# A change to a kernel

A Trainium2 kernel in raw Bass. Each change is traced through the code before it is run; then its result is given, and at the end why.

## The inputs

From the reference program:

~~~python
kernel_name = 'mk_seq_preln_d1_jaxref_r8_e5b9c1'
~~~

The reference program's inputs, by name, type and shape:

~~~text
L0_attn_query: float32 [2, 1024, 128]
L0_attn_W_qkv: float32 [384, 128]
L0_attn_b_qkv: float32 [384]
L0_attn_W_out: float32 [128, 128]
L0_attn_b_out: float32 [128]
L0_attn_quantum_weights: float32 [4, 8, 8]
L0_attn_photonic_phases: float32 [16, 128]
L0_attn_entanglement_gates: float32 [3, 8, 4]
L0_attn_superposition_logits: float32 [4]
L0_ffn_gate_w: float32 [64, 128]
L0_ffn_gate_bias: float32 [64]
L0_ffn_Wg: float32 [64, 88, 128]
L0_ffn_Wu: float32 [64, 88, 128]
L0_ffn_Wd: float32 [64, 128, 88]
L0_ffn_Sg: float32 [176, 128]
L0_ffn_Su: float32 [176, 128]
L0_ffn_Sd: float32 [128, 176]
~~~

## The kernel

This version passes the check below. Parts that the changes do not touch are left out, as marked.

~~~python
from contextlib import ExitStack
import numpy as np
import concourse.bass as bass
from concourse import mybir
F32 = mybir.dt.float32
F32R = mybir.dt.float32r
U32 = mybir.dt.uint32
I32 = mybir.dt.int32
ALU = mybir.AluOpType
ACT = mybir.ActivationFunctionType
AX = mybir.AxisListType
P = 128
T, E = 2048, 128
HEADS, D, CIRC, DEPTH = 8, 16, 4, 3
CHUNK = 512
NCHUNK = T // CHUNK
S = CHUNK // P
# ... lines 18 to 21 left out
NE, NI, NG, TOPG, TOPK = 64, 88, 8, 4, 8
# ... lines 23 to 32 left out
HALVES = 2
HT = TILES // HALVES
# ... lines 35 to 40 left out
D_EARLY, D_STEP, UP_STEP = 24, 8, 4
UP_COL = NE * E
FRONT_COL = D_EARLY * E
W_COLS = UP_COL + 2 * ROWS
# ... lines 45 to 50 stand in the diff
    def __init__(self, eng, sem):
        self.eng, self.sem, self.base, self.k = eng, sem, 0, 0
    def start(self, base):
# ... lines 54 to 60 left out
    def link(self, ins):
        self.after(self.step(ins))
QUARTERS = ((0, 6), (2, 7), (1, 0), (3, 1))
def has_before(n):
    return not (isinstance(n, int) and n == 0)
# ... lines 66 to 71 left out
def build(nc, x_d, wqkv_d, bqkv_d, wout_d, bout_d, qw_d, phase_d, gates_d, logit_d,
# ... lines 73 to 81 left out
    slots_d = [dram(f"slot_rows{h}", [SLOTS, E]) for h in range(HALVES)]
    with ExitStack() as whole:
# ... lines 84 to 95 left out
        tile_col = keep("tile_col", [1, 2, HALVES * P], I32)
        groups_due = keep("groups_due", [1, HALVES, 8], U32)
        w_loaded, slots_filled = sem("w_loaded"), [sem(f"slots_filled{h}") for h in range(HALVES)]
        bank = [whole.enter_context(nc.psum_tensor(f"bank{n}", [P, 512], F32)) for n in range(8)]
# ... lines 100 to 103 left out
def attention(nc, x_rows, wqkv_d, bqkv_d, wout_d, bout_d, qw_d, phase_d, gates_d, logit_d,
              gw_d, gbias_d, v_d, k_d, q_d, y_d, wpack_d, slots_d, wall, w_loaded, x, xn2, rw,
              pos, pos8, rows8, tile_col, groups_due, slots_filled, ident, bank):
    with ExitStack() as ctx:
# ... lines 108 to 133 left out
        gates = sb("gates", [P, DEPTH, 2, 2])
# ... lines 135 to 137 left out
        maps = front(DEPTH, 3, P)
# ... lines 139 to 141 left out
        gain = sb("gain", [P, DEPTH, 2])
# ... lines 143 to 152 left out
        before = sb("before", [P, NG, NG])
        st = sb("st", [P, S, 6])
        mv = sb("mv", [P, S, 2])
        std = sb("std", [P, S])
        rstd = sb("rstd", [P, S])
        rt = sb("rt", [P, S])
        st2 = sb("st2", [P, S, 6])
        mv2 = sb("mv2", [P, S, 2])
        stdb = sb("stdb", [P, S])
        rstd2 = sb("rstd2", [P, S])
        rt2 = sb("rt2", [P, S])
        xn = front(S, E)
        xnT = front(CHUNK)
# ... lines 166 to 171 left out
        state = {(w, a): front(CHUNK) for w in "qk" for a in "xy"}
        sqr_all = front(4, CHUNK)
        sqr = {(w, a): sqr_all[:, 2 * n + m, :] for n, w in enumerate("qk") for m, a in enumerate("xy")}
        sq = sqr_all[:, 0:3, :].rearrange("p a (b d) -> p (a b) d", d=D)\
            .rearrange("p (s h) d -> p s h d", s=S)
        ctrl = {w: front(CHUNK) for w in "qk"}
        gain_t = {(w, a): front(CHUNK) for w in "qk" for a in "xy"}
        fin = {(w, a): front(CHUNK) for w, a in ("qx", "qy", "kx", "ky")}
        fin_nqy = front(CHUNK)
        kbd = sb("kbd", [P, S, HEADS, P])
# ... lines 182 to 185 left out
        mx = sb("mx", [P, 2, 16])
# ... lines 187 to 231 left out
        (x0_in, x_in, small_in, w_in, gw_in, zeroed, upper_set, tick_set, biased, map0_ready, gains_tabled,
         maps_tabled) = (sem(n) for n in (
             "x0_in", "x_in", "small_in", "w_in", "gw_in", "zeroed", "upper_set", "tick_set", "biased", "map0_ready",
             "gains_tabled", "maps_tabled"))
        slots_blank = [sem(f"slots_blank{h}") for h in range(HALVES)]
        v_stored, v_loaded = sem("v_stored"), sem("v_loaded")
        k_stored, k_loaded = sem("k_stored"), sem("k_loaded")
        q_stored, q_loaded = sem("q_stored"), sem("q_loaded")
# ... lines 240 to 243 left out
        (var1, std1, xn_ready, xT_ps, xT_ready, qkv_ps, qkv_ready, sq_ready, ss_ready, norm_ready,
         qk_ready, vsg_ready, qkT_ps, r_ready) = (sem(n) for n in (
             "var1", "std1", "xn_ready", "xT_ps", "xT_ready", "qkv_ps", "qkv_ready", "sq_ready", "ss_ready",
             "norm_ready", "qk_ready", "vsg_ready", "qkT_ps", "r_ready"))
        z_ps = {w: sem(f"z_ps_{w}") for w in "qk"}
        sqr_ready = {w: sem(f"sqr_ready_{w}") for w in "qk"}
        ctrl_ready = {w: sem(f"ctrl_ready_{w}") for w in "qk"}
        gain_ready = {w: sem(f"gain_ready_{w}") for w in "qk"}
        state_ready = {w: sem(f"state_ready_{w}") for w in "qk"}
        neg_ready, abs_ready = sem("neg_ready"), sem("abs_ready")
        (pat_ps, psq_ready, pt_ready, ptT_ps, mb_ready, mbT_ps, dm_ready, ex_ready, z_sum, rz_ready, rz_ps,
         pr_ready, am_ready, r_ps, amp_ready, mix_ps, mix_ready, y_ps, x1_ready) = (sem(n) for n in (
             "pat_ps", "psq_ready", "pt_ready", "ptT_ps", "mb_ready", "mbT_ps", "dm_ready", "ex_ready", "z_sum",
             "rz_ready", "rz_ps", "pr_ready", "am_ready", "r_ps", "amp_ready", "mix_ps", "mix_ready",
             "y_ps", "x1_ready"))
        (var2, std2, xn2_ready, xn2T_ps, xn2T_ready, lg_ps, lg_ready, el_ready) = (sem(n) for n in (
             "var2", "std2", "xn2_ready", "xn2T_ps", "xn2T_ready", "lg_ps", "lg_ready", "el_ready"))
# ... lines 261 to 273 left out
        def _(sp):
# ... lines 275 to 288 left out
            for dst, src in ((wout_in[:, :], wout_d), (bout[:, :], bout_d), (qw[:, :], qw_d),
                             (logit[:, :], logit_d), (phase[:, :], phase_d), (gates[:, :, :, :], gates_d)):
                sp.dma_start(dst, src).then_inc(small_in, 16)
            sp.dma_start(x[:, S:TILES, :], rows[:, S:TILES]).then_inc(x_in, 16)
# ... lines 293 to 301 left out
            def values_in(f):
                sp.wait_ge(v_stored, f * 16 + 16)
                sp.nop(nofuse=True)
                if not has_before(f):
                    sp.wait_ge(zeroed, 2)
                if has_before(f):
# ... lines 308 to 315 left out
            def keys_queries(f):
                kc, qc = k_d[bass.ds(f, 1)], q_d[bass.ds(f, 1)]
                def put(dst, src, done):
                    sp.dma_start(dst, src[:, :].rearrange("p (s n) -> p s n", s=S)).then_inc(done, 16)
                kv = kc.rearrange("a s c h d n -> (a c) (h d) s n")
                qv = qc.rearrange("a s c v h d n -> (a c) v (h d) s n")
                sp.wait_ge(state_ready["q"], f * 6 + 6)
# ... lines 323 to 348 stand in the diff
                sp.dma_start(yd.rearrange("a g i d n -> (a g i) (d n)"), mix[:, :]).then_inc(y_stored, 16)
                sp.wait_ge(y_stored, b * 16 + 16)
                sp.dma_start(yin[:, :, :], yd.rearrange("a g i d n -> (a i d) g n")).then_inc(y_loaded, 16)
            def stages(f=None, b=None, w=None):
                if f is not None:
                    values_out(f)
                if w is not None:
                    measured(w)
                if b is not None:
                    values_in(b)
                if f is not None:
                    keys_queries(f)
            stages(f=0)
            stages(f=1, b=0)
            for j in range(NCHUNK - 2):
                stages(f=j + 2, b=j + 1, w=j)
            measured(NCHUNK - 2)
            values_in(NCHUNK - 1)
            sp.wait_ge(k_stored, NCHUNK * 32)
            sp.wait_ge(q_stored, NCHUNK * 64)
# ... lines 369 to 383 left out
        def _(pool):
# ... lines 385 to 388 left out
            c.link(g.affine_select(out=ident[:, :], in_=ident[:, :], compare_op=ALU.not_equal, fill=1.0,
                                   base=0, pattern=[[-1, P]], channel_multiplier=1))
            c.link(g.memset(shift[:, :], 0.0))
            c.link(g.affine_select(out=shift[:, :], in_=shift[:, :], compare_op=ALU.not_equal, fill=1.0,
                                   base=-D, pattern=[[-1, P]], channel_multiplier=1))
            c.link(g.memset(own_head[:, :], 1.0))
            c.link(g.affine_select(out=own_head[:, :], in_=own_head[:, :], compare_op=ALU.is_gt, fill=0.0,
                                   base=(HEADS - 1) * D, pattern=[[0, 1]], channel_multiplier=-1))
            c.link(g.affine_select(out=stay[:, :], in_=ident[:, :], compare_op=ALU.is_ge, fill=0.0,
                                   base=-(HEADS - 1) * D, pattern=[[0, P]], channel_multiplier=1))
            c.link(g.memset(pair_sum[:, :], 1.0))
            pv = pair_sum[:, :].rearrange("p (a m) -> p a m", a=2)
            c.link(g.affine_select(out=pv, in_=pv, compare_op=ALU.is_ge, fill=0.0, base=0,
                                   pattern=[[0, 2], [-8, 16]], channel_multiplier=1))
            c.link(g.affine_select(out=pv, in_=pv, compare_op=ALU.is_gt, fill=0.0, base=8,
                                   pattern=[[0, 2], [8, 16]], channel_multiplier=-1))
            c.link(g.memset(pair_back[:, :, :], 1.0))
            c.link(g.affine_select(out=pair_back[:, :, :], in_=pair_back[:, :, :], compare_op=ALU.is_ge, fill=0.0,
                                   base=0, pattern=[[256, 4], [1, P]], channel_multiplier=-8))
            c.link(g.affine_select(out=pair_back[:, :, :], in_=pair_back[:, :, :], compare_op=ALU.is_gt, fill=0.0,
                                   base=8, pattern=[[-256, 4], [-1, P]], channel_multiplier=8))
            c.link(g.memset(circ[:, :, :], 0.0))
            cv = circ[:, :, :].rearrange("p c (q i) -> p c q i", q=4)
            for q in range(CIRC):
                c.link(g.affine_select(out=cv[:, q], in_=cv[:, q], compare_op=ALU.not_equal, fill=1.0,
                                       base=-8 * q, pattern=[[-32, 4], [-1, 8]], channel_multiplier=1))
            c.link(g.memset(before[:, :, :], 1.0))
            c.link(g.affine_select(out=before[:, :, :], in_=before[:, :, :], compare_op=ALU.is_gt, fill=0.0,
                                   base=0, pattern=[[1, NG], [-1, NG]], channel_multiplier=0))
# ... lines 418 to 422 left out
            g.memset(kbd[:, :, :, :], 0.0).then_inc(zeroed, 1)
            g.memset(pos[:, :, :], 0.0).then_inc(zeroed, 1)
            pool.wait_ge(zeroed, 3)
            def blank_slots(n):
                h, a = n // BLANKS, n % BLANKS
                blank = slots_d[h].rearrange("(a p r) e -> a p (r e)", a=BLANKS, p=P)
                g.dma_start(blank[a], pos[:, :, :].rearrange("p n e -> p (n e)")).then_inc(slots_blank[h], 16)
            c.link(g.memset(ones[:, :], 1.0))
            c.link(g.memset(upper[:, :], 1.0))
            c.link(g.affine_select(out=upper[:, :], in_=upper[:, :], compare_op=ALU.is_gt, fill=0.0,
                                   base=0, pattern=[[1, P]], channel_multiplier=-1))
            g.iota(tile_i[:, :], pattern=[[0, 1]], base=0, channel_multiplier=1).then_inc(upper_set, 1)
            g.tensor_tensor(maps[:, 0, 0, :], shift[:, :], stay[:, :], ALU.add).then_inc(map0_ready, 1)
            pool.wait_ge(gains_tabled, 2)
            def gains(f, k):
                for w in "qk":
                    pool.wait_ge(ctrl_ready[w], f * DEPTH + k + 1)
                    n = 4 + 2 * k + "qk".index(w)
                    g.tensor_tensor(tick[:, n:n + 1], tick[:, 2:3], tick[:, 2:3], ALU.add)
                    for a in range(2):
                        by, add = (first[:, a, 0:1], first[:, a, 1:2]) if k == 0 else (gain[:, k, a:a + 1], 1.0)
                        g.tensor_scalar(gain_t[w, "xy"[a]][:, :], ctrl[w][:, :], by, add, ALU.mult, ALU.add)\
                            .then_inc(gain_ready[w], 1)
            def slots_out(h):
                pool.wait_ge(slots_blank[h], 16 * BLANKS)
                pool.wait_ge(rows_ready, h + 1)
                scatter(g, h, slots_d, rows8, xn2, slots_filled)
            def bias(f):
                if not has_before(f):
                    pool.wait_ge(tables_ready, 1)
                pool.wait_ge(xn_ready, f * S + S)
                g.tensor_tensor(tick[:, 12:13], tick[:, 2:3], tick[:, 2:3], ALU.add)
                xi = x[:, bass.ds(f * S, S), :]
                g.tensor_tensor(xi, xi, bout[:, :].unsqueeze(1).to_broadcast([P, S, E]), ALU.add).then_inc(biased, 1)
            def stages(f=None, b=None, w=None):
# ... lines 458 to 468 stand in the diff
            for j in range(NCHUNK - 2):
                stages(f=j + 2, b=j + 1, w=j)
            slots_out(0)
        @block.vector
        def _(dve):
# ... lines 474 to 477 left out
            def moments(n, st, mv, rt, var):
                carry()
                for s in range(S):
                    k = c.step(v.bn_stats(st[:, s, :], x[:, bass.ds(n * S + s, 1), :].rearrange("p a e -> p (a e)")))
                c.after(k)
                carry()
                for s in range(S):
                    k = c.step(v.bn_aggr(mv[:, s, :], st[:, s, :]))
                c.after(k)
                v.tensor_scalar(rt[:, :], mv[:, :, 1], LN_EPS, None, ALU.add).then_inc(var, 1)
            def normalise(n, mv, rt, std, rstd, std_ready, dst, ready):
                dve.wait_ge(std_ready, n + 1)
                c.link(v.reciprocal(rstd[:, :], std[:, :]))
                c.link(v.tensor_tensor(rt[:, :], rt[:, :], rstd[:, :], ALU.mult))
                c.link(v.tensor_tensor(rt[:, :], rt[:, :], rstd[:, :], ALU.mult))
                c.link(v.tensor_scalar(rt[:, :], rt[:, :], -0.5, 1.5, ALU.mult, ALU.add))
                c.link(v.tensor_tensor(rstd[:, :], rstd[:, :], rt[:, :], ALU.mult))
                for s in range(S):
                    to = dst[:, n * S + s, :] if dst is xn2 else dst[:, s, :]
                    v.tensor_scalar(to, x[:, bass.ds(n * S + s, 1), :].rearrange("p a e -> p (a e)"),
                                    mv[:, s, 0:1], rstd[:, s:s + 1], ALU.subtract, ALU.mult).then_inc(ready, 1)
            def project(f):
                for s in range(S):
                    dve.wait_ge(qkv_ps, f * S + s + 1)
                    v.tensor_tensor(qkv[:, s, :, :].rearrange("p h d -> p (h d)"), bank[(3, 4, 5, 2)[s]][:, 0:3 * E],
                                    bqkv[:, :], ALU.add).then_inc(qkv_ready, 1)
            def norms(f):
                dve.wait_ge(sq_ready, f + 1)
                c.link(v.tensor_reduce(ss[:, :], sq[:, :, :, :].rearrange("p s h d -> p (s h) d"), AX.X, ALU.add))
                v.tensor_scalar(ss[:, :], ss[:, :], 1e-24, None, ALU.max).then_inc(ss_ready, 1)
            def encode(f):
                dve.wait_ge(norm_ready, f + 1)
                c.link(v.reciprocal(rn[:, :], rn[:, :]))
                rnv = rn[:, :].rearrange("p (s h) -> p s h", s=S)
                for a in range(3):
                    h0 = a * HEADS
                    part = qkv[:, :, h0:h0 + HEADS, :]
                    ins = v.tensor_tensor(part, part,
                                          rnv[:, :, h0:h0 + HEADS].unsqueeze(3).to_broadcast([P, S, HEADS, D]),
                                          ALU.mult)
                    if a < 2:
                        ins.then_inc(qk_ready, 1)
                    else:
                        c.link(ins)
            def sign_values(f):
                vals = qkv[:, :, 2 * HEADS:3 * HEADS, :]
                c.link(v.tensor_reduce(vs[:, :, :], vals.rearrange("p s h d -> p s d h"), AX.X, ALU.add))
                c.link(v.tensor_scalar(vg[:, :, :], vs[:, :, :], 0.0, 2.0, ALU.is_ge, ALU.mult))
                c.link(v.tensor_scalar(vg[:, :, :], vg[:, :, :], 1.0, None, ALU.subtract))
                if has_before(f):
                    dve.wait_ge(v_stored, f * 16)
# ... lines 529 to 544 stand in the diff
                        dst = (fin if k == DEPTH - 1 else state)[w, "xy"[a]]
                        v.tensor_tensor(dst[:, :], bank[b + (a if k else 0)][:, :], gain_t[w, "xy"[a]][:, :], ALU.mult)\
                            .then_inc(state_ready[w], 1)
            def pattern_square(b):
                dve.wait_ge(psq_ready, b + 1)
# ... lines 550 to 556 stand in the diff
            def pattern_less_max(b):
                dve.wait_ge(mbT_ps, b + 1)
                v.tensor_tensor(dm[:, :, :].rearrange("p n h -> p (n h)"), pt[:, :, :].rearrange("p n h -> p (n h)"),
                                bank[6][:, 0:256], ALU.subtract).then_inc(dm_ready, 1)
            def one_over_sum(b):
                dve.wait_ge(z_sum, b + 1)
                v.reciprocal(rz[:, :], bank[7][:, 0:256]).then_inc(rz_ready, 1)
            def probabilities(b):
                dve.wait_ge(rz_ps, b + 1)
                for g in range(4):
                    v.tensor_tensor(pr[:, 8 * g:8 * g + 8, :, :].rearrange("p n c h -> p (n c h)"),
                                    ex[:, 8 * g:8 * g + 8, :, :].rearrange("p n c h -> p (n c h)"),
                                    bank[g // 2][:, (g % 2) * 256:(g % 2) * 256 + 256], ALU.mult)\
                        .then_inc(pr_ready, 1)
            def amplitudes(b, k):
                m, bk = QUARTERS[k]
                dve.wait_ge(abs_ready, b * 4 + k + 1)
                c.link(v.tensor_scalar(amp[:, m, :], amp[:, m, :], 1e-6, 1.0, ALU.max, ALU.min))
                v.scalar_tensor_tensor(out=amp[:, m, :].bitcast(U32), in0=bank[bk][:, :].bitcast(U32),
                                       scalar=0x80000000, in1=amp[:, m, :].bitcast(U32),
                                       op0=ALU.bitwise_and, op1=ALU.bitwise_or).then_inc(amp_ready, 1)
            def residual(b):
# ... lines 579 to 581 left out
                v.tensor_tensor(xi, xi, bank[1][:, :].rearrange("p (s e) -> p s e", s=S), ALU.add)\
                    .then_inc(x1_ready, 1)
                dve.wait_ge(x1_ready, b + 1)
# ... lines 585 to 588 left out
            def scores(r):
                if not has_before(r):
# ... lines 591 to 596 left out
            def groups():
# ... lines 598 to 646 left out
            def places(h):
# ... lines 648 to 659 left out
                if h == 0:
                    for n in range(HALVES):
                        dve.wait_ge(slots_blank[n], 16 * BLANKS)
# ... lines 663 to 725 left out
            def maps_table():
                sin, cos = sc[:, 0, :], sc[:, 1, :]
                for k in range(1, DEPTH):
# ... lines 729 to 754 left out
                v.tensor_tensor(sh_hid[n % 2][0:NI, :], sh_act[n % 2][0:NI, :], bank[3][0:NI, :], ALU.mult)\
                    .then_inc(sh_hid_ready, 1)
            def shared_add(q):
# ... lines 758 to 806 stand in the diff
            dve.wait_ge(tick_set, 1)
            dve.wait_ge(x0_in, 16)
            moments(0, st, mv, rt, var1)
            normalise(0, mv, rt, std, rstd, std1, xn, xn_ready)
            angles_table()
            dve.wait_ge(w_in, 16 * 2)
            project(0)
            gains_table()
            norms(0)
            encode(0)
            maps_table()
# ... lines 818 to 826 stand in the diff
                stages(f=j + 2, b=j + 1, w=j)
            amplitudes(NCHUNK - 2, 0)
            amplitudes(NCHUNK - 2, 1)
            amplitudes(NCHUNK - 2, 2)
            amplitudes(NCHUNK - 2, 3)
            groups()
            experts_picked(NCHUNK - 3)
            places(0)
            pattern_square(NCHUNK - 1)
            pattern_max(NCHUNK - 1)
# ... lines 837 to 839 left out
            pattern_less_max(NCHUNK - 1)
            residual(NCHUNK - 2)
            shared_hidden(1)
            one_over_sum(NCHUNK - 1)
            moments(NCHUNK - 2, st2, mv2, rt2, var2)
            normalise(NCHUNK - 2, mv2, rt2, stdb, rstd2, std2, xn2, xn2_ready)
            probabilities(NCHUNK - 1)
# ... lines 847 to 850 left out
            amplitudes(NCHUNK - 1, 0)
            amplitudes(NCHUNK - 1, 1)
            shared_hidden(3)
            amplitudes(NCHUNK - 1, 2)
            amplitudes(NCHUNK - 1, 3)
            shared_hidden(4)
            shared_add(1)
            groups()
# ... lines 859 to 861 left out
            moments(NCHUNK - 1, st2, mv2, rt2, var2)
            normalise(NCHUNK - 1, mv2, rt2, stdb, rstd2, std2, xn2, xn2_ready)
# ... lines 864 to 867 left out
            groups()
# ... lines 869 to 875 left out
        def _(act):
            a_ = nc.scalar
            def deviation(n, rt, std, var, ready):
                act.wait_ge(var, n + 1)
                a_.activation(std[:, :], rt[:, :], ACT.Sqrt).then_inc(ready, 1)
            def transposed(n, dst, src, ps, ready):
                act.wait_ge(ps, n + 1)
                to = dst[:, n * CHUNK:(n + 1) * CHUNK] if dst is xn2T else dst[:, :]
                a_.activation(to, src[:, :], ACT.Copy).then_inc(ready, 1)
            def squares(f):
                act.wait_ge(qkv_ready, f * S + S)
                a_.activation(sq[:, :, :, :].rearrange("p s h d -> p (s h d)"),
                              qkv[:, :, :, :].rearrange("p s h d -> p (s h d)"), ACT.Square).then_inc(sq_ready, 1)
            def norms(f):
                act.wait_ge(ss_ready, f + 1)
                a_.activation(rn[:, :], ss[:, :], ACT.Sqrt).then_inc(norm_ready, 1)
            def encoded(f):
                for w, bk, n in (("q", 2, 0), ("k", 4, 1)):
                    act.wait_ge(qkT_ps, f * 2 + n + 1)
                    a_.activation(state[w, "x"][:, :], bank[bk][:, :], ACT.Copy).then_inc(r_ready, 1)
                    a_.activation(ctrl[w][:, :], bank[bk][:, :], ACT.Square).then_inc(ctrl_ready[w], 1)
            def state_squares(f, k):
                for w in "qk":
                    act.wait_ge(state_ready[w], f * 6 + 2 * k)
                    for a in "xy":
                        ins = a_.activation(sqr[w, a], state[w, a][:, :], ACT.Square)
                    ins.then_inc(sqr_ready[w], 1)
            def negative(f):
                act.wait_ge(state_ready["q"], f * 6 + 6)
                if has_before(f):
                    act.wait_ge(q_stored, f * 64)
                a_.activation(fin_nqy[:, :], fin["q", "y"][:, :], ACT.Copy, scale=-1.0).then_inc(neg_ready, 1)
            def pattern_squares(b):
                act.wait_ge(pat_ps, b + 1)
                a_.activation(psq[:, :, :, :].rearrange("p n v h -> p (n v h)"), bank[6][:, :], ACT.Square)\
                    .then_inc(psq_ready, 1)
            def exponentials(b):
                act.wait_ge(dm_ready, b + 1)
                for q in range(CIRC):
                    a_.activation(ex[:, :, q, :], dm[:, :, :], ACT.Exp, scale=coef[:, q:q + 1]).then_inc(ex_ready, 1)
            def amplitudes(b):
                act.wait_ge(pr_ready, b * 4 + 4)
                a_.activation(am[:, :, :, :].rearrange("p n c h -> p (n c h)"),
                              pr[:, :, :, :].rearrange("p n c h -> p (n c h)"), ACT.Sqrt, bias=eps[:, 1:2])\
                    .then_inc(am_ready, 1)
# ... lines 921 to 924 left out
            def measured(b):
                act.wait_ge(mix_ps, b + 1)
                a_.activation(mix[:, :], bank[7][:, :], ACT.Copy).then_inc(mix_ready, 1)
# ... lines 928 to 931 left out
                act.wait_ge(tile_row_ps, h + 1)
                a_.activation(tile_col[:, :, h * P:(h + 1) * P], bank[5][0:1, P:3 * P].rearrange("p (k n) -> p k n", k=2),
                              ACT.Copy).then_inc(tile_row_ready, 1)
# ... lines 935 to 976 stand in the diff
            a_.activation(ratio[:, :], sup[:, :], ACT.Exp).then_inc(sup_exp, 1)
            act.wait_ge(angles, 1)
            a_.activation(sc[:, :, :], ang[:, :, :], ACT.Sin).then_inc(sines, 1)
            squares(0)
# ... lines 981 to 986 stand in the diff
            for j in range(NCHUNK - 2):
                stages(f=j + 2, b=j + 1, w=j)
            magnitudes(NCHUNK - 2, 0)
# ... lines 990 to 992 left out
            pattern_squares(NCHUNK - 1)
# ... lines 994 to 996 left out
            exponentials(NCHUNK - 1)
            shared_gate(1)
            deviation(NCHUNK - 2, rt2, stdb, var2, std2)
            amplitudes(NCHUNK - 1)
# ... lines 1001 to 1011 left out
            deviation(NCHUNK - 1, rt2, stdb, var2, std2)
# ... lines 1013 to 1018 left out
        def _(pe):
            t = nc.tensor
            def transpose_x(n, bk, src, ready, ps):
# ... lines 1022 to 1027 stand in the diff
                ins.then_inc(ps, 1)
# ... lines 1029 to 1034 stand in the diff
                             start=True, stop=True).then_inc(qkv_ps, 1)
            def encode(f):
                for n, bk in ((0, 2), (1, 4)):
                    pe.wait_ge(qk_ready, f * 2 + n + 1)
                    for s in range(S):
                        ins = t.transpose(bank[bk][:, s * P:(s + 1) * P],
                                          qkv[:, s, n * HEADS:(n + 1) * HEADS, :].rearrange("p h d -> p (h d)"),
                                          ident[:, :])
                    ins.then_inc(qkT_ps, 1)
            def entangle(f, k):
                if not has_before(f) and k < 2:
                    pe.wait_ge(maps_tabled if k else map0_ready, k + 1)
                for n, (w, bk) in enumerate((("q", 2), ("k", 4))):
                    sx, sy = state[w, "x"], state[w, "y"]
                    if k == 0:
                        pe.wait_ge(r_ready, f * 2 + n + 1)
                        pe.wait_ge(ctrl_ready[w], f * DEPTH + 1)
# ... lines 1052 to 1054 left out
                    pe.wait_ge(state_ready[w], f * 6 + 2 * k)
                    t.matmul(bank[bk][:, :], maps[:, k, 0, :], sx[:, :], start=True, stop=False)
                    t.matmul(bank[bk][:, :], maps[:, k, 2, :], sy[:, :], start=False, stop=True)\
                        .then_inc(z_ps[w], 1)
# ... lines 1059 to 1081 stand in the diff
                pe.wait_ge(mb_ready, b + 1)
                for a in range(2):
                    ins = t.transpose(bank[6][:, a * P:(a + 1) * P],
                                      mb[:, a, :, :].rearrange("p m j -> p (m j)"), ident[:, :])
# ... lines 1086 to 1091 stand in the diff
                                   start=True, stop=True)
                ins.then_inc(z_sum, 1)
            def sums_back(b):
                pe.wait_ge(rz_ready, b + 1)
                for g in range(4):
                    ins = t.matmul(bank[g // 2][:, (g % 2) * 256:(g % 2) * 256 + 256], pair_back[:, g, :], rz[:, :],
                                   start=True, stop=True)
                ins.then_inc(rz_ps, 1)
            def weigh(b, r):
                if r == 0:
# ... lines 1102 to 1113 left out
            def circuits(b):
                for k, (m, _) in enumerate(QUARTERS):
                    pe.wait_ge(amp_ready, b * 4 + max(k, 1) + 1)
# ... lines 1117 to 1126 left out
            def logits(r):
                if not has_before(r):
# ... lines 1129 to 1173 left out
            def shared_down(n):
                pe.wait_ge(sh_hid_ready, n + 1)
                if n >= 2 and n % 2 == 0:
                    pe.wait_ge(sh_added, n // 2)
                for s in range(S):
# ... lines 1179 to 1211 stand in the diff
            stages(f=0)
            stages(f=1, b=0)
            for j in range(NCHUNK - 2):
# ... lines 1215 to 1221 stand in the diff
            shared_up(0)
            pattern_max(NCHUNK - 1)
            max_back(NCHUNK - 1)
# ... lines 1225 to 1228 left out
            sums(NCHUNK - 1)
# ... lines 1230 to 1254 left out
def experts(nc, slots_d, out_rows, wall, x, xn2, rw, pos, pos8, rows8, tile_col, groups_due, slots_filled, ident, bank):
    with ExitStack() as ctx:
# ... lines 1257 to 1260 left out
        RING, X_RING, BACK, BATCH = 4, 8, 32, 4
        LAST = HALVES * GROUPS
# ... lines 1263 to 1271 left out
        x_in = [sem(f"slot_x_in{n}") for n in range(X_RING)]
        y_out = [sem(f"slot_y_out{n}") for n in range(RING)]
        back_in = [sem(f"back_in{n}") for n in range(BACK // BATCH)]
        xT_ps, xT_ready, up_ps, gate_ready, hid_ready, hidT_ps, hidT_ready, down_ps, y_ready = (
# ... lines 1276 to 1284 left out
        def _(sp):
# ... lines 1286 to 1288 left out
            def load(s):
                if s % GROUPS == 0:
                    sp.wait_ge(slots_filled[s // GROUPS], 16 * HT * 8)
                if s >= X_RING:
                    sp.wait_ge(xT_ps, s - X_RING + 1)
                sp.dma_start(slot_x[:, s % X_RING, :, :], rows_of(slots_d, s)).then_inc(x_in[s % X_RING], 16)
# ... lines 1295 to 1315 left out
        def _(pool):
            scatter(nc.gpsimd, 1, slots_d, rows8, xn2, slots_filled)
            for m in range(HALVES * PAIRS):
# ... lines 1319 to 1331 left out
        def _(act):
            a_ = nc.scalar
            def transposed(s):
                act.wait_ge(xT_ps, s + 1)
                if s >= 2:
                    act.wait_ge(up_ps, 2 * (s - 1))
                a_.activation(slot_xT[:, s % 2, :], bank[s % 2][:, :], ACT.Copy).then_inc(xT_ready, 1)
            def silu(s):
                for b in range(2):
# ... lines 1341 to 1343 left out
                    src = bank[2 + 2 * (s % 2) + b][:, 0:4 * NI].rearrange("p (t c) -> p t c", t=2)
                    a_.activation(gate[:, s % 2, 2 * b:2 * b + 2, :], src[:, :, 0:NI], ACT.Silu).then_inc(gate_ready, 1)
# ... lines 1346 to 1359 left out
        def _(dve):
            v = nc.vector
            def hidden(s):
                for b in range(2):
# ... lines 1364 to 1366 left out
                    src = bank[2 + 2 * (s % 2) + b][:, 0:4 * NI].rearrange("p (t c) -> p t c", t=2)
                    v.tensor_tensor(hid[:, s % 2, 2 * b:2 * b + 2, :], gate[:, s % 2, 2 * b:2 * b + 2, :],
                                    src[:, :, NI:2 * NI], ALU.mult).then_inc(hid_ready, 1)
# ... lines 1370 to 1394 left out
            for s in range(LAST + 2):
# ... lines 1396 to 1401 left out
                start, end = (SECOND_BACK, HALVES * PAIRS) if m >= PAIRS else (FIRST_BACK, PAIRS)
# ... lines 1403 to 1406 left out
            for m in range(m, HALVES * PAIRS):
                add_back(m)
        @block.tensor
        def _(pe):
# ... lines 1411 to 1417 left out
            def transpose_x(s, r8):
                pe.wait_ge(x_in[r8], s // X_RING * 16 + 16 if isinstance(s, int) else (s - r8) * 2 + 16)
                if not isinstance(s, int) or s >= 2:
                    pe.wait_ge(xT_ready, s - 1)
                for n in range(GROUP):
                    ins = t.transpose(bank[r8 % 2][:, n * P:(n + 1) * P], slot_x[:, r8, n, :], ident[:, :])
                ins.then_inc(xT_ps, 1)
            def gate_up(s, r4):
                at = columns(s, 0, NI)
                pe.wait_ge(xT_ready, s + 1)
# ... lines 1428 to 1520 left out
~~~

## The check

Each version is built for the chip and then run in the instruction-level simulator with its race detector on. The run must end, and the outputs must be finite and agree with the reference within bounds. A version can fail by a data race, a semaphore race, a deadlock, NaN or inf, wrong values, a read of memory that it has not written, or a refusal by the build. The simulator fills memory that was never written with NaN and refuses most reads of bytes that still belong to an earlier tile.

## Change 1, to the kernel above

~~~diff
--- before.py
+++ after.py
@@ -45,6 +45,7 @@
 W_PARTS = 1 + (NE - D_EARLY) // D_STEP + 2 * (MT // UP_STEP)
 CEIL_SHIFT = 63.5 / P
 BLANKS = SLOTS * E // (P * TILES * NE)
+BLANKED = (((0, 6), (6, 10), (0, 0)), ((10, 16), (16, 21), (0, 0)), ((21, 27), (27, 32), (0, 0)), ((0, 0),) * DEPTH)
 A_HALF, A_PREV, A_PHASE, A_PHASE2, A_CIRC = 0, 3, 6, 7, 8
 NANG = 12
 class Chain:
@@ -323,26 +324,26 @@
                 put(qv[0, 0], fin["q", "x"], q_stored)
                 put(qv[1, 0], fin["q", "y"], q_stored)
                 put(qv[1, 1], fin["q", "x"], q_stored)
+                sp.wait_ge(neg_ready, f + 1)
+                put(qv[0, 1], fin_nqy, q_stored)
                 sp.wait_ge(state_ready["k"], f * 6 + 6)
                 put(kv[0], fin["k", "x"], k_stored)
                 put(kv[1], fin["k", "y"], k_stored)
-                sp.wait_ge(neg_ready, f + 1)
-                put(qv[0, 1], fin_nqy, q_stored)
-                sp.wait_ge(k_stored, f * 32 + 32)
+                sp.wait_ge(q_stored, f * 64 + 64)
                 if has_before(f):
                     sp.wait_ge(pat_ps, f)
-                kb = kc.rearrange("a s c h d n -> (a s) c d h n")
-                for s in range(S):
-                    for a in range(2):
-                        r = 32 * s + 16 * a
-                        sp.dma_start(kbd[r:r + 16, s, :, :], kb[s, a]).then_inc(k_loaded, 16)
-                sp.wait_ge(q_stored, f * 64 + 64)
                 qb = qc.rearrange("a s c v h d n -> (a s) c d (v h) n")
                 for s in range(S):
                     for a in range(2):
                         r = 32 * s + 16 * a
                         sp.dma_start(qs[r:r + 16, :, :, :].rearrange("p v h n -> p (v h) n"), qb[s, a])\
                             .then_inc(q_loaded, 16)
+                sp.wait_ge(k_stored, f * 32 + 32)
+                kb = kc.rearrange("a s c h d n -> (a s) c d h n")
+                for s in range(S):
+                    for a in range(2):
+                        r = 32 * s + 16 * a
+                        sp.dma_start(kbd[r:r + 16, s, :, :], kb[s, a]).then_inc(k_loaded, 16)
             def measured(b):
                 sp.wait_ge(mix_ready, b + 1)
                 yd = y_d[bass.ds(b, 1)]
@@ -458,11 +459,8 @@
                 if f is not None:
                     for k in range(DEPTH):
                         gains(f, k)
-                        if f or k == DEPTH - 1:
-                            for n in range(BLANKS // 4):
-                                done = (f * DEPTH + k - 2) * (BLANKS // 4) + n
-                                if done < HALVES * BLANKS:
-                                    blank_slots(done)
+                        for n in range(*BLANKED[f][k]):
+                            blank_slots(n)
                     bias(f)
             stages(f=0)
             stages(f=1, b=0)
@@ -529,16 +527,16 @@
                 v.tensor_tensor(vsg[:, :, :, :], vals,
                                 vg[:, :, :].unsqueeze(2).to_broadcast([P, S, HEADS, D]), ALU.mult)\
                     .then_inc(vsg_ready, 1)
-            def entangle(f, k):
-                for w, b in (("q", 2), ("k", 4)):
-                    if k:
-                        dve.wait_ge(sqr_ready[w], f * (DEPTH - 1) + k)
-                        v.tensor_tensor(ctrl[w][:, :], sqr[w, "x"], sqr[w, "y"], ALU.add)\
-                            .then_inc(ctrl_ready[w], 1)
+            def controls(f, k):
+                for w in "qk":
+                    dve.wait_ge(sqr_ready[w], f * (DEPTH - 1) + k)
+                    v.tensor_tensor(ctrl[w][:, :], sqr[w, "x"], sqr[w, "y"], ALU.add).then_inc(ctrl_ready[w], 1)
+            def entangle(f, k, only="qk"):
                 if k == DEPTH - 1 and has_before(f):
                     dve.wait_ge(k_stored, f * 32)
                     dve.wait_ge(q_stored, f * 64)
-                for w, b in (("q", 2), ("k", 4)):
+                for w in only:
+                    b = {"q": 2, "k": 4}[w]
                     for a in range(2):
                         dve.wait_ge(z_ps[w], f * 6 + 2 * k + 2)
                         dve.wait_ge(gain_ready[w], f * 6 + 2 * k + a + 1)
@@ -550,7 +548,7 @@
                 v.tensor_tensor(pt[:, :, :], psq[:, :, 0, :], psq[:, :, 1, :], ALU.add).then_inc(pt_ready, 1)
             def pattern_max(b):
                 dve.wait_ge(ptT_ps, b + 1)
-                c.link(v.tensor_reduce(mx[:, :, :], bank[7][:, 0:256].rearrange("p (b m j) -> p b m j", b=2, j=8),
+                c.link(v.tensor_reduce(mx[:, :, :], bank[0][:, 0:256].rearrange("p (b m j) -> p b m j", b=2, j=8),
                                        AX.X, ALU.max))
                 v.tensor_copy(mb[:, :, :, :], mx[:, :, :].unsqueeze(3).to_broadcast([P, 2, 16, 8]))\
                     .then_inc(mb_ready, 1)
@@ -758,49 +756,42 @@
                 dve.wait_ge(sh_down_ps, 2 * q + 2)
                 xi = x[:, q * S:(q + 1) * S, :]
                 v.tensor_tensor(xi, xi, bank[4][:, :].rearrange("p (s e) -> p s e", s=S), ALU.add).then_inc(sh_added, 1)
-            def stages(f=None, b=None, w=None):
-                if f is not None:
-                    moments(f, st, mv, rt, var1)
-                    normalise(f, mv, rt, std, rstd, std1, xn, xn_ready)
+            def stages(f, b=None, w=None):
                 if w is not None:
                     amplitudes(w, 0)
                     amplitudes(w, 1)
-                if f is not None:
-                    project(f)
-                if w is not None and w > 0:
-                    groups()
-                if f is not None:
-                    norms(f)
+                project(f)
+                if f + 1 < NCHUNK:
+                    moments(f + 1, st, mv, rt, var1)
+                norms(f)
+                encode(f)
                 if w is not None:
                     amplitudes(w, 2)
                     amplitudes(w, 3)
-                if f is not None:
-                    encode(f)
-                if b is not None:
-                    pattern_square(b)
-                if f is not None:
-                    sign_values(f)
-                if b is not None:
-                    pattern_max(b)
-                if f is not None:
-                    entangle(f, 0)
+                if f + 1 < NCHUNK:
+                    normalise(f + 1, mv, rt, std, rstd, std1, xn, xn_ready)
+                sign_values(f)
+                if w is not None and w > 0:
+                    groups()
+                pattern_square(b)
+                entangle(f, 0, "q")
+                pattern_max(b)
+                entangle(f, 0, "k")
+                pattern_less_max(b)
+                controls(f, 1)
                 if w is not None and w > 0:
                     experts_picked(w - 1)
-                if b is not None:
-                    pattern_less_max(b)
-                if f is not None:
-                    entangle(f, 1)
+                entangle(f, 1)
+                one_over_sum(b)
+                controls(f, 2)
                 if w is not None:
                     residual(w)
-                if b is not None:
-                    one_over_sum(b)
+                    moments(w, st2, mv2, rt2, var2)
+                entangle(f, 2, "q")
                 if w is not None:
-                    moments(w, st2, mv2, rt2, var2)
                     normalise(w, mv2, rt2, stdb, rstd2, std2, xn2, xn2_ready)
-                if b is not None:
-                    probabilities(b)
-                if f is not None:
-                    entangle(f, 2)
+                entangle(f, 2, "k")
+                probabilities(b)
                 if w is not None:
                     logits(w)
                     scores(w)
@@ -818,9 +809,13 @@
             sign_values(0)
             entangle(0, 0)
             weights_table()
+            controls(0, 1)
+            dve.wait_ge(x_in, 16)
+            moments(1, st, mv, rt, var1)
             entangle(0, 1)
+            normalise(1, mv, rt, std, rstd, std1, xn, xn_ready)
+            controls(0, 2)
             entangle(0, 2)
-            dve.wait_ge(x_in, 16)
             stages(f=1, b=0)
             triangle()
             for j in range(NCHUNK - 2):
@@ -935,42 +930,32 @@
             def shared_gate(n):
                 act.wait_ge(sh_gate_ps, n + 1)
                 a_.activation(sh_act[n % 2][0:NI, :], bank[2][0:NI, :], ACT.Silu).then_inc(sh_silu, 1)
-            def stages(f=None, b=None, w=None):
-                if f is not None:
-                    deviation(f, rt, std, var1, std1)
+            def stages(f, b=None, w=None):
+                transposed(f, xnT, bank[2], xT_ps, xT_ready)
                 if w is not None:
                     magnitudes(w, 0)
                     magnitudes(w, 1)
-                if f is not None:
-                    transposed(f, xnT, bank[2], xT_ps, xT_ready)
+                squares(f)
+                if f + 1 < NCHUNK:
+                    deviation(f + 1, rt, std, var1, std1)
                 if w is not None:
                     magnitudes(w, 2)
-                if f is not None:
-                    squares(f)
-                    norms(f)
-                if w is not None:
                     magnitudes(w, 3)
-                if b is not None:
-                    pattern_squares(b)
-                if f is not None:
-                    encoded(f)
+                norms(f)
+                encoded(f)
+                pattern_squares(b)
                 if w is not None:
                     measured(w)
-                if f is not None:
-                    state_squares(f, 1)
-                if b is not None:
-                    exponentials(b)
-                if f is not None:
-                    state_squares(f, 2)
+                state_squares(f, 1)
+                exponentials(b)
+                state_squares(f, 2)
                 if w is not None:
                     deviation(w, rt2, stdb, var2, std2)
-                if b is not None:
-                    amplitudes(b)
+                negative(f)
+                amplitudes(b)
                 if w is not None:
                     transposed(w, xn2T, bank[6], xn2T_ps, xn2T_ready)
                     sigmoid(w)
-                if f is not None:
-                    negative(f)
             deviation(0, rt, std, var1, std1)
             transposed(0, xnT, bank[2], xT_ps, xT_ready)
             act.wait_ge(sup_exp, 1)
@@ -981,6 +966,7 @@
             norms(0)
             encoded(0)
             state_squares(0, 1)
+            deviation(1, rt, std, var1, std1)
             state_squares(0, 2)
             negative(0)
             stages(f=1, b=0)
@@ -1022,6 +1008,8 @@
                 if not has_before(n) and src is xn:
                     pe.wait_ge(consts, 1)
                 pe.wait_ge(ready, n * S + S)
+                if src is xn and has_before(n):
+                    pe.wait_ge(state_ready["q"], n * 6)
                 for s in range(S):
                     at = src[:, n * S + s, :] if src is xn2 else src[:, s, :]
                     ins = t.transpose(bk[:, s * P:(s + 1) * P], at, ident[:, :])
@@ -1029,6 +1017,8 @@
             def project(f):
                 if not has_before(f):
                     pe.wait_ge(w_in, 16 * 2)
+                else:
+                    pe.wait_ge(state_ready["k"], f * 6)
                 pe.wait_ge(xT_ready, f + 1)
                 for s in range(S):
                     t.matmul(bank[(3, 4, 5, 2)[s]][:, 0:3 * E], xnT[:, s * P:(s + 1) * P], wqkv[:, :],
@@ -1059,23 +1049,25 @@
                     t.matmul(bank[bk + 1][:, :], maps[:, k, 1, :], sx[:, :], start=True, stop=False)
                     t.matmul(bank[bk + 1][:, :], maps[:, k, 0, :], sy[:, :], start=False, stop=True)\
                         .then_inc(z_ps[w], 1)
-            def pattern(b):
-                pe.wait_ge(k_loaded, b * 128 + 128)
-                pe.wait_ge(q_loaded, b * 128 + 128)
-                if has_before(b):
-                    pe.wait_ge(amp_ready, b * 4 - 3)
-                for n in range(P):
+            def pattern(b, half):
+                if half == 0:
+                    pe.wait_ge(k_loaded, b * 128 + 128)
+                    pe.wait_ge(q_loaded, b * 128 + 128)
+                    if has_before(b):
+                        pe.wait_ge(amp_ready, b * 4 - 3)
+                for n in range(half * P // 2, (half + 1) * P // 2):
                     n4, n1 = 2 * (n // 64) + n % 2, n % 64 // 2
                     ins = t.matmul(bank[6][32 * n4:32 * n4 + 32, n1 * 16:n1 * 16 + 16],
                                    kbd[:, :, :, n].rearrange("p s h -> p s h"), qs[:, :, :, n],
                                    start=True, stop=True)
-                ins.then_inc(pat_ps, 1)
+                if half:
+                    ins.then_inc(pat_ps, 1)
             def pattern_max(b):
                 if has_before(b):
-                    pe.wait_ge(mix_ready, b)
+                    pe.wait_ge(amp_ready, b * 4 - 1)
                 pe.wait_ge(pt_ready, b + 1)
                 for a in range(2):
-                    ins = t.transpose(bank[7][:, a * P:(a + 1) * P],
+                    ins = t.transpose(bank[0][:, a * P:(a + 1) * P],
                                       pt[:, 16 * a:16 * a + 16, :].rearrange("p n h -> p (n h)"), ident[:, :])
                 ins.then_inc(ptT_ps, 1)
             def max_back(b):
@@ -1086,6 +1078,8 @@
                 ins.then_inc(mbT_ps, 1)
             def sums(b):
                 pe.wait_ge(ex_ready, b * 4 + 4)
+                if has_before(b):
+                    pe.wait_ge(mix_ready, b)
                 for g in range(4):
                     ins = t.matmul(bank[7][32 * g:32 * g + 32, 0:256], pair_sum[:, :],
                                    ex[:, 8 * g:8 * g + 8, :, :].rearrange("p n c h -> p (n c h)"),
@@ -1179,33 +1173,33 @@
                     ins = t.matmul(bank[4][:, s * P:(s + 1) * P], sh_hid[n % 2][0:NI, s * P:(s + 1) * P],
                                    sh_w[0:NI, n % 2, 2, :], start=n % 2 == 0 and s == 0, stop=n % 2 == 1 and s == S - 1)
                 ins.then_inc(sh_down_ps, 1)
-            def stages(f=None, b=None, w=None):
+            def stages(f, b=None, w=None):
+                transpose_x(f, bank[2], xn, xn_ready, xT_ps)
                 if w is not None:
                     weigh(w, 0)
-                if f is not None:
-                    transpose_x(f, bank[2], xn, xn_ready, xT_ps)
-                    project(f)
+                project(f)
                 if w is not None:
                     weigh(w, 1)
                 if b is not None:
-                    pattern(b)
+                    pattern(b, 0)
+                encode(f)
+                if b is not None:
+                    pattern(b, 1)
+                entangle(f, 0)
+                if b is not None:
+                    pattern_max(b)
                 if w is not None:
                     circuits(w)
-                if f is not None:
-                    encode(f)
-                    entangle(f, 0)
                 if b is not None:
-                    pattern_max(b)
                     max_back(b)
-                if f is not None:
-                    entangle(f, 1)
+                entangle(f, 1)
+                if b is not None:
+                    sums(b)
                 if w is not None:
                     output(w)
+                entangle(f, 2)
                 if b is not None:
-                    sums(b)
                     sums_back(b)
-                if f is not None:
-                    entangle(f, 2)
                 if w is not None:
                     transpose_x(w, bank[6], xn2, xn2_ready, xn2T_ps)
                     logits(w)
@@ -1215,7 +1209,8 @@
                 stages(f=j + 2, b=j + 1, w=j)
             weigh(NCHUNK - 2, 0)
             weigh(NCHUNK - 2, 1)
-            pattern(NCHUNK - 1)
+            pattern(NCHUNK - 1, 0)
+            pattern(NCHUNK - 1, 1)
             circuits(NCHUNK - 2)
             places(0)
             tile_row(0)
~~~

### Trace

1. Hunks in order.
- `BLANKED`: constant table, three (start, end) pairs per `f`.
- SP `keys_queries`: the q stores and loads move ahead of the k ones. It touches `fin`, `fin_nqy`, `qs`, `kbd` and `q_stored`, `k_stored`, `neg_ready`, `pat_ps`.
- Pool `stages`: blank DMAs follow `BLANKED`.
- DVE: `controls` is split from `entangle`, which gains `only`; `pattern_max` reads bank 0 instead of bank 7; `stages` is reordered, with `moments`/`normalise` one chunk ahead, and `one_over_sum(b)` now precedes `residual(w)`.
- DVE and ACT preambles: chunk 1 statistics are brought forward.
- ACT `stages`: reordered.
- PE: `transpose_x` and `project` gain `state_ready` waits; `pattern` is halved; `pattern_max` writes bank 0 and waits on `amp_ready`; `sums` waits on `mix_ready`; `stages` is reordered.
- PE tail: two `pattern` halves.

2. Does `BLANKED` cover every blank once? The old schedule issued `BLANKS // 4` per gain step for `f` = 0 to 3, at `f` = 0 only in the last step, bounded by `HALVES * BLANKS`. The new ranges are 0-6, 6-10, 10-16, 16-21, 21-27 and 27-32, covering 0 to 31, which is the full count if `BLANKS` is 16. The definitions of `SLOTS` and `TILES` are left out. Eight full steps of four would give the same 32, as the new ranges intend. `pool.wait_ge(zeroed, 3)` stands before the first blank, so `pos` is zeroed by then.

3. SP loads. `qs` is overwritten only after `pat_ps >= f`, and that wait still precedes both the `qs` and the `kbd` loads. The reads of the DRAM copies follow `q_stored >= f*64+64` and `k_stored >= f*32+32`. `put(qv[0,1], fin_nqy)` follows `neg_ready >= f+1`. On ACT, `negative(f)` needs `state_ready["q"] >= f*6+6`, given by DVE `entangle(f, 2, "q")`. There is no cycle: that entangle does not wait on chunk f's stores.

4. Look-ahead statistics. Stage f=1 starts with `project(1)`; its `xn` comes from the preamble's `normalise(1)`. Can `normalise(2)` overwrite `xn` while PE still transposes chunk 1? DVE `project(1)` waited `qkv_ps` up to 8. Those matmuls need `xT_ready >= 2`, which ACT gives after `xT_ps >= 2`, which the transposes raise. So the read is complete. ACT writes `std` for chunk 2 only after `var1 >= 3`, raised after DVE finished chunk 1's use. The preamble's new `moments(1)` has `dve.wait_ge(x_in, 16)` before it.

5. Banks 2 to 5 across stages. `transpose_x(1)` writes bank 2 after `state_ready["q"] >= 6`, that is, after the last q product of chunk 0 read banks 2 and 3. `project(1)` writes banks 3, 4, 5 and 2 after `state_ready["k"] >= 6` and `xT_ready >= 2`, which covers banks 4 and 5 and ACT's read of bank 2.

6. Bank 0 for `pattern_max`. With b=1 the wait is `amp_ready >= 3`: the first three amplitudes of chunk 0 in `QUARTERS` order, banks 6, 7, 0. So bank 0's last reader is done. DVE reads it after `ptT_ps >= 2`. The later `sums_back` into bank 0 follows `rz_ready`, which `one_over_sum(b)` raises after `pattern_max(b)` on DVE, and its `c.link` and `mb_ready` chain put the reduce before `mbT_ps`. Bank 0 holds.

7. Banks 6 and 7. `pattern(1, 0)` waits `amp_ready >= 1`, the bank 6 quarter. `max_back` writes bank 6 after `mb_ready`, downstream of ACT's `psq_ready`. `sums(1)` writes bank 7 after `mix_ready >= 1`, so ACT `measured(0)` has read the circuit output.

8. Bank 1. Its users in stage f=2, b=1, w=0 are `output(0)`, read by `residual(0)` as `bank[1][:, :]`, and `sums_back(1)`, which writes `bank[g // 2]`, so g=2 and 3 go to bank 1. On PE the order is now `sums(1)`, `output(0)`, `entangle(2, 2)`, `sums_back(1)`. What makes `sums_back(1)` wait for `residual(0)`? Its only wait is `pe.wait_ge(rz_ready, b + 1)`, that is `rz_ready >= 2`.

9. Who raises `rz_ready`? DVE `one_over_sum(1)`. Before the change DVE ran `residual(w)` and then `one_over_sum(b)`, and `residual` itself contains `dve.wait_ge(x1_ready, b + 1)`, so `rz_ready` implied that bank 1 was read. Now the DVE order is `entangle(2,1)`, `one_over_sum(1)`, `controls(2,2)`, `residual(0)`. `rz_ready` reaches 2 with `residual(0)` still to come.

10. Could another PE wait close it? `entangle(2, 2)` waits `state_ready[w] >= 2*6+4 = 16`, raised by DVE `entangle(2, 1)`, which precedes `one_over_sum(1)`. The left-out lines 1052 to 1054 sit after the `k == 0` waits. `output(0)` itself must precede `residual(0)`, so it cannot wait on it. The first PE wait downstream of the residual is `xn2_ready` in `transpose_x(w, bank[6], ...)`, issued after `sums_back`. Nothing printed orders the pair.

11. The opposite order is not forced either: `residual(0)` follows `controls(2,2)`, which waits `sqr_ready` ≥ 5 from ACT's `state_squares(2, 2)`. Nothing there depends on `sums_back(1)`. So PE may write bank 1 before or during the DVE read. The Trainium skill says a TensorE write and a VectorE access in one bank and quadrant at once raise a collision, and both operands here span all partitions. The same pair recurs in the next middle stage (f=3, b=2, w=1). The tail keeps `residual(NCHUNK - 2)` before `one_over_sum(NCHUNK - 1)`, so it is not exposed.

12. Deadlock before that point? In stage f=2, PE `pattern_max(1)` needs `pt_ready`, from DVE after `sign_values(2)`; ACT `pattern_squares(1)` follows `encoded(2)`, fed by PE `encode(2)`, issued earlier. `max_back` needs `mb_ready`, which DVE raises after `entangle(2,0,"q")`, whose matmuls precede it on PE. `sums(1)` needs `ex_ready`; ACT `exponentials(1)` follows `state_squares(2,1)`, which needs only DVE `entangle(2,0)`. No cycle appears, so the run should reach bank 1.

13. Weighing: steps 2 to 7 and 12 close on printed waits. Step 9 leaves bank 1 with a PE write and a DVE read unordered, because the reorder removed the implied order carried by `rz_ready`. A race detector is expected to report this in stage f=2; wrong sums would be the secondary symptom. Forecast: a data race on PSUM bank 1 between `sums_back(b)` and `residual(w)`.

Verdict before the run: it fails with a data race (chance of passing: 6 in 100).

### Result

The version failed with a data race.

~~~text
PsumBankConflict: PSUM bank conflict (core 0): PE WRITE(bank1) and the earlier DVE READ(bank1) both use PSUM bank 1, partitions 0-31, and nothing orders them: the earlier instruction is DVE instruction #236 and engine PE is only synchronized with DVE instructions through #233.
Prior Instruction I-1185 : DVE TensorTensor wait:S[biased]>=1 out=[dt.float32@x_set:[[2048, 128], [1, 512]]] in=[dt.float32@x_set:[[2048, 128], [1, 512]], dt.float32@bank1_set:[[512, 128], [1, 512]]] op=AluOpType.add  update:S[x1_ready]++1
Current Instruction I-2715 :  PE Matmult out=[dt.float32@bank1_set:[[512, 128], [1, 256]]] in=[dt.float32@rz_set:[[256, 128], [1, 256]], dt.float32@pair_back_set+256:[[512, 128], [1, 128]]] start_tensor_calc=True stop_tensor_calc=True tile_size=(128, 128) tile_position=(0, 0) 
~~~

## Trying a fix

Step 9 found this: Prior I-1185, DVE #236, is `residual(0)` reading bank 1; current I-2715 is `sums_back(1)` at g=2, with PE synchronized only through #233. The repair can supply `x1_ready >= b` on PE; moving `residual` back would undo the new order.

~~~diff
--- before.py
+++ after.py
@@ -1088,4 +1088,6 @@
             def sums_back(b):
                 pe.wait_ge(rz_ready, b + 1)
+                if has_before(b):
+                    pe.wait_ge(x1_ready, b)
                 for g in range(4):
                     ins = t.matmul(bank[g // 2][:, (g % 2) * 256:(g % 2) * 256 + 256], pair_back[:, g, :], rz[:, :],
~~~

`residual(b - 1)` brings `x1_ready` to b on its bank 1 read, so the write follows it, in both middle stages and the tail. No cycle appears: `residual(w)` needs `output(w)`, the bias and `controls(f, 2)`, none downstream of `sums_back(b)`. A second fault is possible, since `logits` and `weigh` use banks in left-out lines and the reorder reaches them; a pass is still more likely than not. Chance of passing: 72 in 100.

The patched version passed the check.

The pass confirms that `residual` and `sums_back` were the only fault the check still held against this version; the patched version was not run on a chip. The patch cures it and keeps the whole change. It orders slightly more than bank 1 needs: the g=0 and g=1 matmuls write bank 0 and wait too, giving up that overlap with `residual`. Waiting just before g=2 would do.

## Why change 1 failed

A wait on a semaphore covers only what is ordered before the increments it counts, on the producer's engine or, through that engine's own waits, on others. `rz_ready` protected bank 1 only while `residual(w)` preceded `one_over_sum(b)` on DVE. `x1_ready` is raised by the read itself, so a wait on it no longer depends on DVE's order. The PSUM page of the Trainium skill says that a TensorE write and a VectorE read in one bank and quadrant at once raise a collision and give wrong data.

The trace in hindsight. The forecast was right. Steps 8 to 11 decided it.

Step 11 has a false number, "`sqr_ready` ≥ 5": `f * (DEPTH - 1) + k` with f=2, k=2 is 6. The argument stands.

Step 8's list of bank 1's users is incomplete: in the same stage `amplitudes(0, 3)`, through `(3, 1)` in `QUARTERS`, and `probabilities(1)`, through `bank[g // 2]`, read bank 1 too. The unordered pair is unchanged.

Step 2 rested on left-out definitions of `SLOTS` and `TILES`, so 16 blanks was an assumption. Step 10 rested in part on left-out lines in `entangle`; the message settles that no such line ordered the pair. The patched version's pass agrees with steps 3 to 7 and with step 12's finding of no cycle.

To carry over. When a reorder moves one instruction ahead of another on an engine, check each semaphore it raises for orders that waiters on other engines got from the old sequence, here a PSUM bank's last read before its reuse.
